# A change to a kernel

A Trainium2 kernel in raw Bass. Each change is traced through the code before it is run; then its result is given, and at the end why.

## The inputs

From the reference program:

~~~python
kernel_name = 'mk_flamingo_gated_d1_seqx_r4_4456f3'
~~~

The reference program's inputs, by name, type and shape:

~~~text
x: float32 [32, 112, 512]
ctx_512: float32 [32, 375, 128]
g_xattn: float32 [1]
g_ffn: float32 [1]
L0_xattn_Wq: float32 [2048, 512]
L0_xattn_w_kc_q: float32 [16, 128, 384]
L0_xattn_w_kc_kv: float32 [16, 128, 128]
L0_xattn_W_qr: float32 [16, 384, 64]
L0_xattn_W_kr: float32 [16, 128, 64]
L0_xattn_Wo: float32 [512, 2048]
L0_ffn_w1: float32 [2048, 512]
L0_ffn_w2: float32 [512, 2048]
~~~

## The kernel

This version passes the check below. Parts that the changes do not touch are left out, as marked.

~~~python
from contextlib import ExitStack
import numpy as np
import concourse.bass as bass
from concourse import mybir
F32 = mybir.dt.float32
BF16 = mybir.dt.bfloat16
F32R = mybir.dt.float32r
ALU = mybir.AluOpType
ACT = mybir.ActivationFunctionType
AX = mybir.AxisListType
P = 128
B, S, DM = 32, 112, 512
L, LJ = 375, 3
LP = L // LJ
H, K, DC, DQ, R = 16, 128, 128, 384, 64
HID = 2048
GB = 4
NG = B // GB
GT = GB * S
CH = 4
CW = CH * S
CPB = H // CH
NC = GB * CPB
KT = DM // P
HT = HID // P
# ... lines 26 to 43 left out
def program(nc, t):
    with ExitStack() as ctx:
        def sb(name, shape, dt=F32):
            return ctx.enter_context(nc.sbuf_tensor(name, shape, dt))
        ident = sb("ident", [P, P])
        gate_x = sb("gate_x", [P, 1])
        gate_f = sb("gate_f", [P, 1])
        bank = ctx.enter_context(nc.psum_tensor("bank", [P, 8, BANK], F32))
# ... lines 52 to 70 left out
        with ExitStack() as inner:
# ... lines 72 to 81 left out
            with ExitStack() as s:
                ffn(nc, t, w, s, ident, stat, rstd, root, halves, bank)
def rstd_steps(nc, dve, act_root, done, stat, halves, rstd, root):
    v, y, r = root[:, 0, :], root[:, 1, :], root[:, 2, :]
    for b in range(B):
        last = nc.vector.bn_aggr(stat[:, b, :], halves[:, b, :])
    last.then_inc(done, 1)
    dve.wait_ge(done, 1)
    nc.vector.tensor_scalar(v, stat[:, :, 1], EPS, None, ALU.add).then_inc(done, 1)
    dve.wait_ge(act_root, 1)
    nc.vector.reciprocal(r, y).then_inc(done, 1)
    dve.wait_ge(done, 3)
    nc.vector.tensor_tensor(r, v, r, ALU.mult).then_inc(done, 1)
    dve.wait_ge(done, 4)
    nc.vector.tensor_tensor(r, r, y, ALU.add).then_inc(done, 1)
    dve.wait_ge(done, 5)
    nc.vector.tensor_scalar(r, r, 0.5, None, ALU.mult).then_inc(done, 1)
    dve.wait_ge(done, 6)
    nc.vector.reciprocal(rstd[:, :], r).then_inc(done, 1)
    dve.wait_ge(done, 7)
def prepare(nc, t, w, s, ident, gate_x, gate_f, bank):
    def sb(name, shape, dt=F32):
        return s.enter_context(nc.sbuf_tensor(name, shape, dt))
    def sem(name):
        return s.enter_context(nc.semaphore(name))
# ... lines 107 to 111 left out
    kv_in = sb("kv_in", [P, 2, DC])
# ... lines 113 to 120 left out
    fixed_in, head_in = sem("fixed_in"), [sem("head_in0"), sem("head_in1")]
    x_got = [sem(f"x_got{i}") for i in range(GB)]
    stored, xT_kept = sem("wvo_stored"), sem("xT_kept")
    x_stat, x_step, x_rooted, normed, x_turned, x_high, x_read = (
        sem("x_stat"), sem("x_step"), sem("x_rooted"), sem("x_normed"), sem("x_turned"), sem("x_high"), sem("x_read"))
    turned, small_out, folded, head_done = sem("turned"), sem("small_out"), sem("folded"), sem("head_done")
    wq_high, wvo_high, kc_high, kc_done = sem("wq_high"), sem("wvo_high"), sem("kc_high"), sem("kc_done")
    wq_out, a_out, made = sem("wq_out"), sem("a_out"), sem("made")
# ... lines 129 to 131 left out
    def _(sp):
        sp.dma_start(ident[:, :], t["identity"][:, :]).then_inc(fixed_in, 16)
        sp.dma_start(gate_x[:, :], t["g_xattn"].rearrange("(a b) -> a b", a=1).to_broadcast((P, 1))).then_inc(fixed_in, 16)
        sp.dma_start(gate_f[:, :], t["g_ffn"].rearrange("(a b) -> a b", a=1).to_broadcast((P, 1))).then_inc(fixed_in, 16)
        def one(ap, h):
            return ap[bass.ds(h, 1), :, :].rearrange("a q r -> (a q) r")
        def load(hh, p):
# ... lines 139 to 156 left out
        for p in range(2):
            load(0, p)
        with sp.Fori(0, H // 2 - 1) as hh:
            for p in range(2):
                store(hh * 2 + p)
                load(hh + 1, p)
# ... lines 163 to 169 left out
    def _(pool):
# ... lines 171 to 173 left out
        pool.sem_inc(kc_done, 2)
        for b in range(GB):
            load_x(0, b)
        def body(hh, more):
            for p in range(2):
                h = hh * 2 + p
                high, low = (w["Wkq"][:, part, bass.ds(h, 1), :, :].rearrange("p a j q -> p (a j) q") for part in range(2))
                pool.wait_ge(head_in[p], (hh + 1) * (16 * HEAD_DMAS))
                nc.gpsimd.tensor_copy(high, kc_in[:, p, :, :]).then_inc(kc_high, 1)
                pool.wait_ge(kc_high, h + 1)
                nc.gpsimd.tensor_tensor(low, kc_in[:, p, :, :], high.bitcast(F32), ALU.subtract).then_inc(kc_done, 1)
            if more:
# ... lines 186 to 191 left out
    def _(pe):
        pe.wait_ge(fixed_in, 48)
        pe.sem_inc(head_done, 2)
        pe.sem_inc(x_turned, GB)
        with pe.Fori(0, H // 2) as hh:
            for p in range(2):
# ... lines 198 to 200 left out
                for i in range(KT):
                    mm = nc.tensor.transpose(bank[:, 0, i * P:(i + 1) * P], wq_in[:, p, i * P:(i + 1) * P], ident[:, :])
                mm.then_inc(turned, 1)
                for i in range(KT):
                    nc.tensor.transpose(bank[:, 1, i * P:(i + 1) * P], wo_in[:, p, i, :], ident[:, :])
                for j in range(3):
                    nc.tensor.transpose(bank[0:R, 2, j * P:(j + 1) * P], qr_in[:, p, j, :], ident[:, :])
                nc.tensor.transpose(bank[0:R, 2, DQ:DQ + P], kr_in[:, p, :], ident[:, :]).then_inc(turned, 1)
                pe.wait_ge(small_out, h * 2 + 2)
                pe.wait_ge(a_out, h + 1)
                for j in range(3):
                    mm = nc.tensor.matmul(bank[:, 3, j * P:(j + 1) * P], rT[:, p, j * P:(j + 1) * P], rT[:, p, DQ:DQ + P], start=True, stop=True)
                mm.then_inc(folded, 1)
                pe.wait_ge(made, h + 1)
                nc.tensor.matmul(bank[:, 4, :], kv_in[:, p, :], woT[:, :], start=True, stop=True).then_inc(head_done, 1)
            for b in range(GB):
# ... lines 217 to 219 left out
                for i in range(KT):
                    mm = nc.tensor.transpose(bank[:, 5 + b % 2, i * S:(i + 1) * S], rows[:, b, i * P:(i + 1) * P], ident[0:S, 0:S])
                mm.then_inc(x_turned, 1)
    def wqT(part, h):
        return w["WqT"][:, part, bass.ds(h, 1), :, :].rearrange("p a t k -> p (a t k)")
    @block.scalar
    def _(act):
# ... lines 227 to 229 left out
        act.sem_inc(stored, 16)
        act.sem_inc(xT_kept, 16)
        with act.Fori(0, H // 2) as hh:
            for p in range(2):
                h = hh * 2 + p
                act.wait_ge(turned, h * 2 + 1)
                nc.scalar.copy(wqT(0, h), bank[:, 0, :]).then_inc(wq_high, 1)
                act.wait_ge(folded, h + 1)
                nc.scalar.copy(w["A"][:, bass.ds(h, 1), :, :].rearrange("p a t k -> p (a t k)"), bank[:, 3, 0:DQ]).then_inc(a_out, 1)
                act.wait_ge(head_done, h + 3)
                act.wait_ge(stored, h * 16 + 16)
                nc.scalar.copy(wvo[:, 0, :], bank[:, 4, :]).then_inc(wvo_high, 1)
# ... lines 242 to 245 left out
            for b in range(GB):
                act.wait_ge(x_turned, hh * GB + (b + 1 + GB))
                nc.scalar.copy(xT[:, 0, :, b, :], bank[:, 5 + b % 2, 0:GT].rearrange("p (t s) -> p t s", t=KT)).then_inc(x_high, 1)
    @block.vector
    def _(dve):
        dve.sem_inc(wq_out, 1)
        dve.sem_inc(a_out, 1)
        dve.sem_inc(made, 1)
        dve.sem_inc(x_read, 2)
        with dve.Fori(0, H // 2) as hh:
            for p in range(2):
# ... lines 257 to 262 left out
                nc.vector.tensor_tensor(wqT(1, h), bank[:, 0, :], wqT(0, h).bitcast(F32), ALU.subtract).then_inc(wq_out, 1)
                dve.wait_ge(wvo_high, h + 1)
                nc.vector.tensor_tensor(wvo[:, 1, :], bank[:, 4, :], wvo[:, 0, :].bitcast(F32), ALU.subtract).then_inc(made, 1)
                if p == 0:
                    v, y, r = small[:, 0, :], small[:, 1, :], small[:, 2, :]
                    for b in range(GB):
                        dve.wait_ge(x_got[b], (hh + 1) * 16)
                        last = nc.vector.bn_stats(halves[:, b, :], rows[:, b, :])
                    last.then_inc(x_stat, 1)
                    dve.wait_ge(x_stat, hh + 1)
                    nc.vector.memset(v, EPS).then_inc(x_step, 1)
                    for b in range(GB):
                        last = nc.vector.bn_aggr(stat[:, b, :], halves[:, b, :])
                    last.then_inc(x_step, 1)
                    dve.wait_ge(x_step, hh * 8 + 2)
                    nc.vector.tensor_tensor(v, stat[:, :, 1], v, ALU.add).then_inc(x_step, 1)
            dve.wait_ge(x_rooted, hh + 1)
            nc.vector.reciprocal(r, y).then_inc(x_step, 1)
            dve.wait_ge(x_step, hh * 8 + 4)
            nc.vector.tensor_tensor(r, v, r, ALU.mult).then_inc(x_step, 1)
            dve.wait_ge(x_step, hh * 8 + 5)
            nc.vector.tensor_tensor(r, r, y, ALU.add).then_inc(x_step, 1)
            dve.wait_ge(x_step, hh * 8 + 6)
            nc.vector.tensor_scalar(r, r, 0.5, None, ALU.mult).then_inc(x_step, 1)
            dve.wait_ge(x_step, hh * 8 + 7)
            nc.vector.reciprocal(small[:, 3, :], r).then_inc(x_step, 1)
            dve.wait_ge(x_step, hh * 8 + 8)
            for b in range(GB):
                nc.vector.tensor_scalar(rows[:, b, :], rows[:, b, :], stat[:, b, 0:1], small[:, 3, b:b + 1],
                                        ALU.subtract, ALU.mult).then_inc(normed, 1)
            for b in range(GB):
                dve.wait_ge(x_high, hh * GB + (b + 1))
                nc.vector.tensor_tensor(xT[:, 1, :, b, :], bank[:, 5 + b % 2, 0:GT].rearrange("p (t s) -> p t s", t=KT),
                                        xT[:, 0, :, b, :].bitcast(F32), ALU.subtract).then_inc(x_read, 1)
def project(nc, t, w, s, bank):
    def sb(name, shape, dt=F32):
        return s.enter_context(nc.sbuf_tensor(name, shape, dt))
    def sem(name):
        return s.enter_context(nc.semaphore(name))
# ... lines 302 to 307 left out
    table_in, xnT_got = sem("table_in"), sem("xnT_got")
    kept = [sem("absorbed_kept0"), sem("absorbed_kept1")]
    q_made, q_high_ready, qT_ready, big_made, swap_ready, part_done = (
        sem("q_made"), sem("q_high_ready"), sem("qT_ready"), sem("big_made"), sem("swap_ready"), sem("part_done"))
    summed, eff_made, eff_ready = sem("rope_summed"), sem("eff_made"), sem("eff_ready")
# ... lines 313 to 326 left out
    def _(pool):
# ... lines 328 to 330 left out
        def body(g, more):
            for h in range(H):
                if more and h == H - 2:
# ... lines 334 to 336 left out
                for m, j in enumerate(ORDER):
                    pool.wait_ge(part_done, (g * H + h) * 3 + (m + 1))
                    nc.gpsimd.tensor_tensor(r[:, 0, j, :], r[:, 0, j, :], r[:, 1, j, :], ALU.add).then_inc(summed, 1)
# ... lines 340 to 344 left out
    def _(pe):
# ... lines 346 to 349 left out
        def xn(part, i):
            return xnT[:, part, i, :, :].rearrange("p b s -> p (b s)")
        def project_head(g, h):
# ... lines 353 to 355 left out
            for i in range(KT):
                mm = three(bank[:, 6, 0:GT], w["WqT"][:, 0, h, i, :], w["WqT"][:, 1, h, i, :], xn(0, i), xn(1, i),
                           i == 0, i == KT - 1)
            mm.then_inc(q_made, 1)
        def enlarge(g, h):
# ... lines 361 to 363 left out
            for j in range(3):
                mm = three(bank[:, 3 * (h % 2) + j, 0:GT], w["Wkq"][:, 0, h, j, :], w["Wkq"][:, 1, h, j, :],
                           q_high[:, h % 2, :], q_low[:, :], True, True)
            mm.then_inc(big_made, 1)
        def absorb(g, h):
            pe.wait_ge(eff_ready, g * H + (h + 1))
            for m, j in enumerate(ORDER):
                pe.wait_ge(summed, (g * H + h) * 3 + (m + 1))
                mm = nc.tensor.matmul(bank[:, 7, 0:GT], w["A"][:, h, j, :], rope[:, h % 2, 0, j, :], start=(m == 0), stop=(m == 2))
            mm.then_inc(eff_made, 1)
# ... lines 374 to 382 left out
    def _(act):
        act.sem_inc(eff_ready, 1)
        act.sem_inc(kept[0], 16)
        act.sem_inc(kept[1], 16)
        with act.Fori(0, NG) as g:
            for h in range(H + 3):
                if h < H:
# ... lines 390 to 392 left out
                    nc.scalar.copy(q_high[:, h % 2, :], bank[:, 6, 0:GT]).then_inc(q_high_ready, 1)
                if h >= 3:
# ... lines 395 to 397 left out
                    nc.scalar.copy(absorbed[:, k % 2, :], bank[:, 7, 0:GT]).then_inc(eff_ready, 1)
                if 1 <= h <= H:
                    k = h - 1
                    act.wait_ge(big_made, g * H + h)
                    nc.scalar.copy(rope[0:64, k % 2, 1, 1, :], bank[64:128, 3 * (k % 2) + 1, 0:GT])
                    nc.scalar.copy(rope[64:128, k % 2, 1, 1, :], bank[0:64, 3 * (k % 2) + 1, 0:GT]).then_inc(swap_ready, 1)
    @block.vector
    def _(dve):
        dve.sem_inc(qT_ready, 1)
        dve.wait_ge(table_in, 32)
        def table(tab, a, b, n):
            return tab[:, a:b, :].rearrange("p j (a s) -> p j a s", a=1).to_broadcast((P, n, GB, S))
        def rotate(g, h):
            big, r = bank[:, 3 * (h % 2):3 * (h % 2) + 3, 0:GT].rearrange("p j (b s) -> p j b s", b=GB), rope[:, h % 2, :, :, :]
            dve.wait_ge(big_made, g * H + (h + 1))
            if h >= 2:
                dve.wait_ge(eff_made, g * H + (h - 1))
            def part(kind, j, src, tab):
                return nc.vector.tensor_tensor(r[:, kind, j:j + 1, :].rearrange("p j (b s) -> p j b s", b=GB),
                                               src, table(tab, j, j + 1, 1), ALU.mult)
            part(0, 0, big[:, 0:1, :, :], cos_q)
            part(1, 0, big[:, 2:3, :, :], sin_q).then_inc(part_done, 1)
            part(0, 2, big[:, 2:3, :, :], cos_q)
            part(1, 2, big[:, 0:1, :, :], sin_q).then_inc(part_done, 1)
            dve.wait_ge(swap_ready, g * H + (h + 1))
            part(0, 1, big[:, 1:2, :, :], cos_q)
            part(1, 1, r[:, 1, 1:2, :].rearrange("p j (b s) -> p j b s", b=GB), sin_q).then_inc(part_done, 1)
        with dve.Fori(0, NG) as g:
            for h in range(H + 3):
                if h < H:
                    dve.wait_ge(q_high_ready, g * H + (h + 1))
                    if h >= 1:
                        dve.wait_ge(big_made, g * H + h)
                    nc.vector.tensor_tensor(q_low[:, :], bank[:, 6, 0:GT], q_high[:, h % 2, :].bitcast(F32), ALU.subtract).then_inc(qT_ready, 1)
                if 1 <= h <= H:
                    rotate(g, h - 1)
def attend(nc, t, w, s, ident, gate_x, halves, bank):
    def sb(name, shape, dt=F32):
        return s.enter_context(nc.sbuf_tensor(name, shape, dt))
    def sem(name):
# ... lines 438 to 471 stand in the diff
    x1_kept = [sem(f"xk{b}") for b in range(GB)]
    block = s.enter_context(nc.Block())
    def score_tiles(i):
# ... lines 475 to 486 stand in the diff
        with eng.Fori(0, NG - 1) as g:
            body(g, True)
        body(NG - 1, False)
    @block.sync
    def _(sp):
        def load_q(g, c):
            sp.dma_start(QC[:, c * CH:(c + 1) * CH, :, :].rearrange("p h b s -> p h (b s)"),
                         t["absorbed"][bass.ds(g * H + c * CH, CH), :, :].rearrange("h p c -> p h c")).then_inc(q_got[c], 16)
        def body(g, more):
            for b in range(GB):
                sp.wait_ge(x1_ready, g * GB + (b + 1))
                sp.dma_start(x_res[:, b, :], t["x"][bass.ds(g * GB + b, 1), :, :].rearrange(
                    "a s d -> (a s) d")).then_inc(res_got[b], 16)
            if more:
                for c in range(CPB):
                    sp.wait_ge(part_low, g * H + (c + 1) * CH)
                    load_q(g + 1, c)
            for b in range(GB):
                sp.wait_ge(x1_ready, g * GB + (b + 5))
                sp.dma_start(t["x1"][bass.ds(g * GB + b, 1), :, :].rearrange("a s d -> (a s) d"),
                             x1[:, b, :]).then_inc(x1_kept[b], 16)
        for tab, name in ((cos_k, "cos_k"), (sin_k, "sin_k")):
            sp.dma_start(tab[:, :, :], t[name][:, :, :]).then_inc(fixed_in, 16)
        for c in range(CPB):
            load_q(0, c)
        groups(sp, body)
        for q in range(GB):
            sp.wait_ge(x1_kept[q], 16 * (NG + 1))
    @block.gpsimd
    def _(pool):
        def load_kv(n):
            pool.dma_start(kv_raw[:, :, :], t["ctx_512"][bass.ds(n, 1), :, :].rearrange(
                "a (p j) d -> (a p) j d", j=LJ)).then_inc(kv_got, 16)
        def sines(n):
            pool.wait_ge(kv_got, n * 16 + 16)
# ... lines 522 to 534 stand in the diff
        def q_rest(g, i):
            pool.wait_ge(q_high, g * NC + (i + 1))
            nc.gpsimd.tensor_tensor(q_parts[:, i % 2, 1, :, :], chunk(i), q_parts[:, i % 2, 0, :, :].bitcast(F32),
                                    ALU.subtract).then_inc(q_ready, 1)
        def body(g, more):
# ... lines 540 to 575 stand in the diff
            pe.wait_ge(q_ready, g * NC + (i + 1))
# ... lines 577 to 583 stand in the diff
                c_high, c_low = (flat(q_parts[:, i % 2, part, :, :]) for part in range(2))
                nc.tensor.matmul(out, k_high, c_high, start=True, stop=False, skip_group_check=True)
                nc.tensor.matmul(out, k_high, c_low, start=False, stop=False, skip_group_check=True)
                mm = nc.tensor.matmul(out, k_low, c_high, start=False, stop=False, skip_group_check=True)
            mm.then_inc(scored, 1)
        def turn_max(g, i, more):
# ... lines 590 to 599 stand in the diff
        def add_shift(g, i):
            pe.wait_ge(shift_ready, g * NC + (i + 1))
            for j in range(LJ):
# ... lines 603 to 645 stand in the diff
                for m in range(KT):
                    high, low = (w["Wvo"][:, h, part, m * P:(m + 1) * P] for part in range(2))
                    c_high, c_low = (ctx_parts[:, h % 2, part, :] for part in range(2))
                    nc.tensor.matmul(bank[:, m, 0:GT], high, c_high, start=(h == 0), stop=False)
                    nc.tensor.matmul(bank[:, m, 0:GT], high, c_low, start=False, stop=False)
                    mm = nc.tensor.matmul(bank[:, m, 0:GT], low, c_high, start=False, stop=(h == H - 1))
                mm.then_inc(part_used, 1)
            mm = None
            pe.wait_ge(outT_ready, g * 2 + 2)
            for b in range(GB):
# ... lines 656 to 682 stand in the diff
        def body(g, more):
# ... lines 684 to 719 stand in the diff
        def low(g, h):
            dve.wait_ge(part_high, g * H + (h + 1))
            nc.vector.tensor_tensor(ctx_parts[:, h % 2, 1, :], QC[:, h, :, :].rearrange("p b s -> p (b s)"),
                                    ctx_parts[:, h % 2, 0, :].bitcast(F32), ALU.subtract).then_inc(part_low, 1)
        def kvT_rest(g, b):
# ... lines 725 to 765 stand in the diff
            nc.vector.tensor_copy(outT[:, 2:4, :], bank[:, 2:4, 0:GT]).then_inc(outT_ready, 1)
            for b in range(GB):
                n = g * GB + b
                dve.wait_ge(out_turned, n + 1)
                dve.wait_ge(res_got[b], g * 16 + 16)
                dve.wait_ge(x1_kept[b], g * 16 + 16)
                nc.vector.scalar_tensor_tensor(x1[:, b, :], bank[0:S, 4 + b, :], gate_x[0:S, :], x_res[:, b, :],
# ... lines 773 to 779 stand in the diff
    def sb(name, shape, dt=F32):
        return s.enter_context(nc.sbuf_tensor(name, shape, dt))
    def sem(name):
        return s.enter_context(nc.semaphore(name))
    IN = 4
    ident_b = sb("ident_b", [P, P], BF16)
    ones_f = sb("ones_f", [P, P])
    w_in = sb("w_in", [P, IN, HID])
    magnitude = sb("magnitude", [P, HID])
    low = sb("low", [P, 2, HID], BF16)
    tern = sb("tern", [P, 2, HID], BF16)
    total = sb("total", [P, IN, 1])
    scale = sb("scale", [P, IN, 3])
    diag = sb("diag", [P, 2, P])
    w_got = [sem(f"wg{i}") for i in range(IN)]
    summed, scale_step, low_ready, tern_ready, w_turned, w_out, row_made, row_out, ident_set = (
        sem("summed"), sem("scale_step"), sem("low_ready"), sem("tern_ready"), sem("w_turned"), sem("w_out"),
        sem("row_made"), sem("row_out"), sem("ident_set"))
    NT = KT + HT
    block = s.enter_context(nc.Block())
    def tile_of(n):
        return (HID if n < KT else DM), n % 2
    @block.sync
    def _(sp):
        for n in range(NT):
            width = tile_of(n)[0]
# ... lines 806 to 810 left out
    def _(pool):
        for n in range(NT):
# ... lines 813 to 816 left out
            nc.gpsimd.tensor_scalar(low[:, q, 0:width], w_in[:, n % IN, 0:width], scale[:, n % IN, 2:3], None,
                                    ALU.is_lt).then_inc(low_ready, 1)
    @block.vector
    def _(dve):
        nc.vector.memset(ones_f[:, :], 1.0)
        nc.vector.tensor_copy(ident_b[:, :], ident[:, :]).then_inc(ident_set, 1)
        for n in range(NT + 2):
            if n < NT:
                sc = scale[:, n % IN, :]
                dve.wait_ge(summed, n + 1)
                nc.vector.tensor_scalar(sc[:, 0:1], total[:, n % IN, :], 1.0 / tile_of(n)[0], 1e-5, ALU.mult, ALU.max).then_inc(scale_step, 1)
                dve.wait_ge(scale_step, 3 * n + 1)
                nc.vector.tensor_scalar(sc[:, 1:2], sc[:, 0:1], 0.5, None, ALU.mult).then_inc(scale_step, 1)
                nc.vector.tensor_scalar(sc[:, 2:3], sc[:, 0:1], -0.5, None, ALU.mult).then_inc(scale_step, 1)
            if 1 <= n <= NT:
# ... lines 832 to 835 left out
                nc.vector.tensor_scalar(diag[:, q, :], ident[:, :], scale[:, k % IN, 0:1], None, ALU.mult)
                dve.wait_ge(low_ready, k + 1)
                nc.vector.scalar_tensor_tensor(tern[:, q, 0:width], w_in[:, k % IN, 0:width], scale[:, k % IN, 1:2],
                                               low[:, q, 0:width], ALU.is_gt, ALU.subtract).then_inc(tern_ready, 1)
            if n >= 2:
# ... lines 841 to 843 left out
                if k < KT:
                    nc.vector.tensor_scalar(w["w2s"][:, k * P:(k + 1) * P], bank[:, 6 + q, 0:P], gate_f[:, :], None, ALU.mult).then_inc(row_out, 1)
# ... lines 846 to 848 left out
    def _(pe):
        pe.wait_ge(ident_set, 1)
        for n in range(NT):
# ... lines 852 to 860 left out
            nc.tensor.matmul(bank[:, 6 + q, 0:P], ones_f[:, :], diag[:, q, :], start=True, stop=True).then_inc(row_made, 1)
    @block.scalar
    def _(act):
        seen = 0
        for step in range(NT + 2):
# ... lines 866 to 878 left out
            if n < KT:
                for half in range(2):
                    last = nc.scalar.copy(w["w2T"][:, half * 8:half * 8 + 8, n * P:(n + 1) * P],
                                          bank[:, 3 * q + half, :].bitcast(BF16).rearrange("p (i c) -> p i c", c=P))
            else:
                m = n - KT
                last = nc.scalar.copy(w["w1T"][:, :, m * P:(m + 1) * P],
                                      bank[:, 3 * q, 0:BANK // 2].bitcast(BF16).rearrange("p (i c) -> p i c", c=P))
            last.then_inc(w_out, 1)
def ffn(nc, t, w, s, ident, stat, rstd, root, halves, bank):
    def sb(name, shape, dt=F32):
        return s.enter_context(nc.sbuf_tensor(name, shape, dt))
    def sem(name):
        return s.enter_context(nc.semaphore(name))
    RING = 4
# ... lines 894 to 903 left out
    shift = sb("ln_shift", [S, B])
    z = sb("z", [S, 2, DM])
    low = sb("minus_magic", [P, 1])
    x_got = [sem(f"f_xg{i}") for i in range(RING)]
    kept = [sem(f"f_k{i}") for i in range(RING)]
    root_done, root_step, shift_ready = sem("f_root_done"), sem("f_root_step"), sem("f_shift")
    y_ready, y_step, y_quant, y_turned, yT_ready = (
        sem("y_ready"), sem("y_step"), sem("y_quant"), sem("y_turned"), sem("yT_ready"))
    hid_made, hid_ready, gelu_done, h_maxed, h_step, h_quant, h_turned, hT_even, hT_odd = (
        sem("hid_made"), sem("hid_ready"), sem("gelu_done"), sem("h_maxed"), sem("h_step"), sem("h_quant"),
        sem("h_turned"), sem("hT_even"), sem("hT_odd"))
    z_made, z_ready, out_ready = sem("z_made"), sem("z_ready"), sem("out_ready")
# ... lines 916 to 932 left out
    def chunk(q):
        return slice(q * BANK, (q + 1) * BANK)
# ... lines 935 to 951 left out
    def _(pool):
        pool.sem_inc(out_ready, 4)
        for q in range(RING):
            pool.sem_inc(kept[q], 16)
        def step(i, o):
            n, r = tile(i, o - 1), (o - 1) % RING
            if n is not None:
                pool.wait_ge(z_ready, n + 2)
                pool.wait_ge(kept[r], turn(i, o - 1) * 16)
                nc.gpsimd.tensor_tensor(out[:, r, :], z[:, (o - 1) % 2, :], x1[:, r, :], ALU.add).then_inc(out_ready, 1)
        pipeline(pool, step)
    @block.vector
    def _(dve):
        nc.vector.memset(low[:, :], -MAGIC).then_inc(shift_ready, 1)
        dve.sem_inc(yT_ready, 1)
        dve.sem_inc(hid_ready, 4)
        dve.sem_inc(hT_even, 1)
        dve.sem_inc(z_ready, 1)
        rstd_steps(nc, dve, root_done, root_step, stat, halves, rstd, root)
        nc.vector.scalar_tensor_tensor(shift[:, :], stat[:, :, 0], -1.0, rstd[:, :], ALU.mult, ALU.mult).then_inc(shift_ready, 1)
        def made(b, bo, q):
            dve.wait_ge(hid_made, b * NQ + (q + 1))
            nc.vector.scalar_tensor_tensor(hid[:, bo % 2, chunk(q)], bank[0:S, q, :], top[:, bo % RING, 1:2],
                                           w["w1s"][0:S, chunk(q)], ALU.mult, ALU.mult).then_inc(hid_ready, 1)
        def maxed(b, bo, q):
            dve.wait_ge(gelu_done, b * NQ + (q + 1))
            nc.vector.tensor_reduce(h_top[:, bo % RING, q:q + 1], hid[:, bo % 2, chunk(q)], AX.X, ALU.max,
                                    apply_absolute_value=True).then_inc(h_maxed, 1)
        def turned(c, co, q):
            dve.wait_ge(h_turned, c * NQ + (q + 1))
            nc.vector.tensor_scalar(hT[:, co % 2, 4 * q:4 * q + 4, :], bank[:, 4, 0:GT].rearrange("p (i s) -> p i s", i=4),
                                    MAGIC, None, ALU.subtract).then_inc(hT_even, 1)
        def step(i, o):
# ... lines 985 to 995 left out
            if a is not None:
                m = top[:, ao % RING, :]
                dve.wait_ge(y_ready, a + 1)
                nc.vector.tensor_reduce(m[:, 0:1], y[:, ao % 2, :], AX.X, ALU.max, apply_absolute_value=True).then_inc(y_step, 1)
                dve.wait_ge(y_step, a * 3 + 1)
                nc.vector.tensor_scalar(m[:, 1:2], m[:, 0:1], 1e-5, 1.0 / 127.0, ALU.max, ALU.mult).then_inc(y_step, 1)
                dve.wait_ge(y_step, a * 3 + 2)
                nc.vector.reciprocal(m[:, 2:3], m[:, 1:2]).then_inc(y_step, 1)
            if b is not None:
# ... lines 1005 to 1009 left out
                nc.vector.tensor_reduce(m[:, 4:5], m[:, 0:4], AX.X, ALU.max).then_inc(h_step, 1)
                dve.wait_ge(h_step, b * 3 + 1)
                nc.vector.tensor_scalar(m[:, 5:6], m[:, 4:5], 1e-5, 1.0 / 127.0, ALU.max, ALU.mult).then_inc(h_step, 1)
                dve.wait_ge(h_step, b * 3 + 2)
                nc.vector.reciprocal(m[:, 6:7], m[:, 5:6]).then_inc(h_step, 1)
            if c is not None:
                turned(c, co, 2)
            if a is not None:
                dve.wait_ge(y_turned, a + 1)
                nc.vector.tensor_scalar(yT[:, ao % 2, :, :], bank[:, 6, 0:GT].rearrange("p (i s) -> p i s", i=KT),
                                        MAGIC, None, ALU.subtract).then_inc(yT_ready, 1)
            if d is not None:
                dve.wait_ge(z_made, d + 1)
                dve.wait_ge(out_ready, d + 3)
                nc.vector.scalar_tensor_tensor(z[:, do % 2, :], bank[0:S, 7, :], h_top[:, do % RING, 5:6], w["w2s"][0:S, :],
                                               ALU.mult, ALU.mult).then_inc(z_ready, 1)
        pipeline(dve, step)
    @block.scalar
    def _(act):
        act.sem_inc(hT_odd, 1)
        act.wait_ge(root_step, 2)
        nc.scalar.activation(root[:, 1, :], root[:, 0, :], ACT.Sqrt).then_inc(root_done, 1)
        act.wait_ge(shift_ready, 2)
        def quant(c, co, q):
            if q == 0:
                act.wait_ge(h_step, c * 3 + 3)
            part = hid[:, co % 2, chunk(q)]
            nc.scalar.activation(part, part, ACT.Copy, bias=MAGIC, scale=h_top[:, co % RING, 6:7]).then_inc(h_quant, 1)
        def gelu(b, bo, q):
            act.wait_ge(hid_ready, b * NQ + (q + 5))
            part = hid[:, bo % 2, chunk(q)]
            nc.scalar.activation(part, part, ACT.Gelu_apprx_tanh).then_inc(gelu_done, 1)
        def turned(c, co, q):
            act.wait_ge(h_turned, c * NQ + (q + 1))
            nc.scalar.activation(hT[:, co % 2, 4 * q:4 * q + 4, :], bank[:, 5, 0:GT].rearrange("p (i s) -> p i s", i=4),
                                 ACT.Identity, bias=low[:, :]).then_inc(hT_odd, 1)
        def step(i, o):
# ... lines 1047 to 1050 left out
            for q in range(NQ):
# ... lines 1052 to 1055 left out
                if q == 1 and a is not None:
                    act.wait_ge(x_got[ao % RING], turn(i, ao) * 16)
                    nc.scalar.activation(y[:, ao % 2, :], x1[:, ao % RING, :], ACT.Identity, bias=shift[:, bass.ds(a, 1)],
                                         scale=rstd[:, bass.ds(a, 1)]).then_inc(y_ready, 1)
                if q == 2 and c is not None:
                    turned(c, co, 1)
            if a is not None:
                act.wait_ge(y_step, a * 3 + 3)
                nc.scalar.activation(y_q[:, ao % 2, :], y[:, ao % 2, :], ACT.Copy, bias=MAGIC,
                                     scale=top[:, ao % RING, 2:3]).then_inc(y_quant, 1)
# ... lines 1066 to 1069 left out
    def _(pe):
        def first(i, o, b, q):
# ... lines 1072 to 1074 left out
            for k in range(KT):
                mm = nc.tensor.matmul(bank[0:S, q, :], yT[:, o % 2, k, :], w["w1T"][:, k, chunk(q)],
                                      start=(k == 0), stop=(k == KT - 1))
            mm.then_inc(hid_made, 1)
        def turn_hid(i, o, c, q):
            pe.wait_ge(h_quant, c * NQ + (q + 1))
            pe.wait_ge(hT_odd if q % 2 else hT_even, c * 2 + (q // 2 + 1))
            for k in range(4):
                mm = nc.tensor.transpose(bank[:, 4 + q % 2, k * S:(k + 1) * S],
                                         hid[:, o % 2, (4 * q + k) * P:(4 * q + k + 1) * P], ident[0:S, 0:S])
            mm.then_inc(h_turned, 1)
        def second(i, o, d, q):
# ... lines 1087 to 1090 left out
            for k in range(4 * q, 4 * q + 4):
                mm = nc.tensor.matmul(bank[0:S, 7, :], hT[:, o % 2, k, :], w["w2T"][:, k, :], start=(k == 0), stop=(k == HT - 1))
            if q == NQ - 1:
                mm.then_inc(z_made, 1)
        def step(i, o):
# ... lines 1096 to 1110 left out
            if a is not None:
                pe.wait_ge(y_quant, a + 1)
                pe.wait_ge(yT_ready, a + 1)
                for k in range(KT):
                    mm = nc.tensor.transpose(bank[:, 6, k * S:(k + 1) * S], y_q[:, o % 2, k * P:(k + 1) * P], ident[0:S, 0:S])
                mm.then_inc(y_turned, 1)
# ... lines 1117 to 1138 left out
~~~

## The check

Each version is built for the chip and then run in the instruction-level simulator with its race detector on. The run must end, and the outputs must be finite and agree with the reference within bounds. A version can fail by a data race, a semaphore race, a deadlock, NaN or inf, wrong values, a read of memory that it has not written, or a refusal by the build. The simulator fills memory that was never written with NaN and refuses most reads of bytes that still belong to an earlier tile.

## Change 1, to the kernel above

~~~diff
--- before.py
+++ after.py
@@ -438,34 +438,31 @@
         return s.enter_context(nc.semaphore(name))
     cos_k, sin_k = sb("cos_k_sb", [LP, LJ, DC]), sb("sin_k_sb", [LP, LJ, DC])
     ones_b = sb("ones_b", [P, P], BF16)
-    ones_f = sb("a_ones_f", [P, P])
-    ones_r = sb("ones_r", [LP, P], F32R)
     QC = sb("QC", [P, H, GB, S])
     ctx_parts = sb("ctx_parts", [P, 2, 2, GT], F32R)
     outT = sb("outT", [P, KT, GT])
     q_parts = sb("q_parts", [P, 2, 2, CH, S], F32R)
     kv_raw = sb("kv_raw", [LP, LJ, DC])
     kv_tmp = sb("kv_tmp", [LP, LJ, DC])
-    kv_rot = sb("kv_rot", [LP, LJ, DC])
-    kv_parts = sb("kv_parts", [LP, 2, 2, LJ, DC], F32R)
+    kv_sb = sb("kv_sb", [LP, 2, LJ, DC + 1])
     kvT_parts = sb("kvT_parts", [P, 2, 2, LJ, LP], F32R)
     top3 = sb("top3", [LP, 2, CH, S])
     neg_max = sb("neg_max", [S, 2, CH])
     shift = sb("shift", [S, 2, CH, S], BF16)
-    probs = sb("probs", [LP, LJ, CW])
-    p_parts = sb("p_parts", [LP, 2, 2, LJ, CW], F32R)
-    r_sum = sb("r_sum", [P, 2, CW])
+    probs = sb("probs", [LP, 2, LJ, CW])
+    ctx_n = sb("ctx_n", [S, 2, CH // 2, DC])
+    r_sum = sb("r_sum", [S, 2, CH // 2])
     x_res = sb("x_res", [S, GB, DM])
     x1 = sb("x1_rows", [S, GB, DM])
     fixed_in, wvo_got, ones_set = sem("fixed_in2"), sem("wvo_got"), sem("ones_set")
     q_got = [sem(f"q_got{c}") for c in range(CPB)]
     q_high, q_ready = sem("q_part_high"), sem("q_part_ready")
-    kv_got, kv_step, kv_ready, kv_high, kv_low = sem("kv_got"), sem("kv_step"), sem("kv_ready"), sem("kv_high"), sem("kv_low")
+    kv_got, kv_step, kv_ready = sem("kv_got"), sem("kv_step"), sem("kv_ready")
     kv_turned, kvT_high, kvT_ready = sem("kv_turned"), sem("kvT_high"), sem("kvT_ready")
     scored, top3_ready, top3_turned, max_ready, shift_ready, shifted = (
         sem("scored"), sem("top3_ready"), sem("top3_turned"), sem("max_ready"), sem("shift_ready"), sem("shifted"))
-    exp_done, p_high, p_low, sums_made, sum_read, ctx_made, ctx_ready = (
-        sem("exp_done"), sem("p_high"), sem("p_low"), sem("sums_made"), sem("sum_read"), sem("ctx_made"), sem("ctx_ready"))
+    probs_ready, ctx_made, sum_read, ctx_ready, ctx_turned, ctxT_ready = (
+        sem("probs_ready"), sem("ctx_made"), sem("sum_read"), sem("ctx_ready"), sem("ctx_turned"), sem("ctxT_ready"))
     part_high, part_low, part_used = sem("part_high"), sem("part_low"), sem("part_used")
     out_made, outT_ready, out_turned, x1_ready = sem("out_made"), sem("outT_ready"), sem("out_turned"), sem("x1_ready")
     res_got = [sem(f"rg{b}") for b in range(GB)]
@@ -475,12 +472,17 @@
         return bank[0:LP, 3 * (i % 2):3 * (i % 2) + LJ, 0:CW]
     top3_T = bank[0:S, 7, 0:CH * P].rearrange("p (u l) -> p u l", u=CH)[:, :, 0:LP]
     kvT_out = bank[:, 7, 0:L].rearrange("p (j l) -> p j l", j=LJ)
+    ctx_out = bank[0:S, 6, 0:(CH // 2) * (DC + 1)].rearrange("p (u c) -> p u c", c=DC + 1)
+    CREDIT = 2 * CPB
     TURN = CPB - 2
     def next_batch(i, more, step):
         return i < NC and i % CPB == step and (i < NC - CPB or more)
     def chunk(i):
         b, h = i // CPB, CH * (i % CPB)
         return QC[:, h:h + CH, b, :]
+    def halves_of(i, e):
+        b, h = i // CPB, CH * (i % CPB) + e * (CH // 2)
+        return QC[:, h:h + CH // 2, b, :]
     def flat(ap):
         return ap.rearrange("p u s -> p (u s)")
     def groups(eng, body):
@@ -522,13 +524,13 @@
             half = DC // 2
             nc.gpsimd.tensor_tensor(kv_tmp[:, :, 0:half], kv_raw[:, :, half:DC], sin_k[:, :, 0:half], ALU.mult)
             nc.gpsimd.tensor_tensor(kv_tmp[:, :, half:DC], kv_raw[:, :, 0:half], sin_k[:, :, half:DC], ALU.mult).then_inc(kv_step, 1)
-        def cosines(n, load):
+        def cosines(n, q, load, wait=True):
             pool.wait_ge(kv_step, n * 2 + 1)
             nc.gpsimd.tensor_tensor(kv_raw[:, :, :], kv_raw[:, :, :], cos_k[:, :, :], ALU.mult).then_inc(kv_step, 1)
             pool.wait_ge(kv_step, n * 2 + 2)
-            pool.wait_ge(kv_turned, n + 1)
-            pool.wait_ge(kv_low, n + 1)
-            nc.gpsimd.tensor_tensor(kv_rot[:, :, :], kv_raw[:, :, :], kv_tmp[:, :, :], ALU.add).then_inc(kv_ready, 1)
+            if wait:
+                pool.wait_ge(ctx_made, n * CREDIT)
+            nc.gpsimd.tensor_tensor(kv_sb[:, q, :, 0:DC], kv_raw[:, :, :], kv_tmp[:, :, :], ALU.add).then_inc(kv_ready, 1)
             if load:
                 pool.wait_ge(kv_ready, n + 1)
                 load_kv(n + 1)
@@ -540,36 +542,28 @@
             for i in range(NC + 1):
                 if i + 1 < NC:
                     q_rest(g, i + 1)
-                if i >= 1:
-                    k = i - 1
-                    for j in range(LJ):
-                        pool.wait_ge(p_high, (g * NC + k) * LJ + (j + 1))
-                        nc.gpsimd.tensor_tensor(p_parts[:, k % 2, 1, j, :], probs[:, j, :],
-                                                p_parts[:, k % 2, 0, j, :].bitcast(F32), ALU.subtract).then_inc(p_low, 1)
                 if next_batch(i, more, 0):
                     sines(g * GB + (i // CPB + 1))
                 if next_batch(i, more, 1):
-                    cosines(g * GB + (i // CPB + 1), more or i // CPB < GB - 2)
+                    cosines(g * GB + (i // CPB + 1), (i // CPB + 1) % 2, more or i // CPB < GB - 2)
             if more:
                 q_rest(g + 1, 0)
         load_kv(0)
         for h in range(0, H, 4):
             pool.dma_start(w["Wvo"][:, h:h + 4, :, :], t["wvo"][h:h + 4].rearrange("h p k d -> p h k d")).then_inc(wvo_got, 16)
         pool.wait_ge(fixed_in, 32)
-        pool.sem_inc(kv_turned, 1)
-        pool.sem_inc(kv_low, 1)
-        pool.sem_inc(p_low, LJ)
+        nc.gpsimd.memset(kv_sb[:, :, :, DC:DC + 1], 1.0).then_inc(ones_set, 1)
         sines(0)
-        cosines(0, True)
+        cosines(0, 0, True, wait=False)
         q_rest(0, 0)
         groups(pool, body)
     @block.tensor
     def _(pe):
-        pe.sem_inc(ctx_made, 2)
+        pe.sem_inc(ctx_made, CREDIT)
         def turn_kv(g, b):
             pe.wait_ge(kv_ready, g * GB + (b + 1))
             for j in range(LJ):
-                mm = nc.tensor.transpose(kvT_out[:, j, :], kv_rot[:, j, :], ident[0:LP, 0:LP])
+                mm = nc.tensor.transpose(kvT_out[:, j, :], kv_sb[:, b % 2, j, 0:DC], ident[0:LP, 0:LP])
             mm.then_inc(kv_turned, 1)
         def score(g, i):
             b, c = i // CPB, i % CPB
@@ -577,7 +571,7 @@
             if c == 0:
                 pe.wait_ge(kvT_ready, g * GB + (b + 1))
             if i >= 2:
-                pe.wait_ge(exp_done, (g * NC + (i - 1)) * LJ)
+                pe.wait_ge(probs_ready, g * NC + (i - 1))
             for j in range(LJ):
                 out = score_tiles(i)[:, j, :]
                 k_high, k_low = (kvT_parts[:, b % 2, part, j, :] for part in range(2))
@@ -590,10 +584,8 @@
             if i == 0:
                 pe.wait_ge(x1_ready, g * GB + GB)
             pe.wait_ge(top3_ready, g * NC + (i + 1))
-            if i >= 2:
-                pe.wait_ge(sum_read, g * NC + (i - 1))
-            if next_batch(i, more, TURN):
-                pe.wait_ge(kvT_ready, g * GB + (i // CPB + 2))
+            if i >= 3:
+                pe.wait_ge(ctxT_ready, g * (2 * NC) + (2 * i - 4))
             for u in range(CH):
                 mm = nc.tensor.transpose(top3_T[:, u, :], top3[:, i % 2, u, :], ident[0:LP, 0:LP])
             mm.then_inc(top3_turned, 1)
@@ -603,43 +595,45 @@
                 mm = nc.tensor.matmul(score_tiles(i)[:, j, :], ones_b[0:S, 0:LP], flat(shift[:, i % 2, :, :]),
                                       start=False, stop=True, skip_group_check=True)
             mm.then_inc(shifted, 1)
-        def sums(g, i):
-            pe.wait_ge(p_low, (g * NC + (i + 1)) * LJ + LJ)
-            if i >= 1:
-                pe.wait_ge(sum_read, g * NC + i)
-            pe.wait_ge(max_ready, g * NC + min(i + 2, NC))
-            for part in range(2):
+        def context(g, i, e):
+            pe.wait_ge(probs_ready, g * NC + (i + 1))
+            if 2 * i + e:
+                pe.wait_ge(ctx_ready, g * (2 * NC) + (2 * i + e))
+            for u in range(CH // 2):
+                a = (e * (CH // 2) + u) * S
                 for j in range(LJ):
-                    mm = nc.tensor.matmul(bank[:, 7, 0:CW], ones_r[:, :], p_parts[:, i % 2, part, j, :],
-                                          start=(part == 0 and j == 0), stop=(part == 1 and j == LJ - 1))
-            mm.then_inc(sums_made, 1)
-        def context(g, i):
-            b = i // CPB
-            if i % CPB == 0:
-                pe.wait_ge(kv_low, g * GB + (b + 2))
-            if i >= 1:
-                pe.wait_ge(ctx_ready, g * NC + i)
-            for j in range(LJ):
-                k_high, k_low = (kv_parts[:, b % 2, part, j, :] for part in range(2))
-                p_hi, p_lo = (p_parts[:, i % 2, part, j, :] for part in range(2))
-                nc.tensor.matmul(bank[:, 6, 0:CW], k_high, p_hi, start=(j == 0), stop=False)
-                nc.tensor.matmul(bank[:, 6, 0:CW], k_high, p_lo, start=False, stop=False)
-                mm = nc.tensor.matmul(bank[:, 6, 0:CW], k_low, p_hi, start=False, stop=(j == LJ - 1))
+                    mm = nc.tensor.matmul(ctx_out[:, u, :], probs[:, i % 2, j, a:a + S], kv_sb[:, (i // CPB) % 2, j, :],
+                                          start=(j == 0), stop=(j == LJ - 1), skip_group_check=True)
             mm.then_inc(ctx_made, 1)
+        def turn_context(g, i, e):
+            n = 2 * i + e
+            pe.wait_ge(ctx_ready, g * (2 * NC) + (n + 1))
+            if n:
+                pe.wait_ge(ctxT_ready, g * (2 * NC) + n)
+            for u in range(CH // 2):
+                mm = nc.tensor.transpose(bank[:, 7, u * S:(u + 1) * S], ctx_n[:, e, u, :], ident[0:S, 0:S])
+            mm.then_inc(ctx_turned, 1)
         def body(g, more):
-            for i in range(NC + 2):
+            for i in range(NC + 3):
                 if i < NC:
                     score(g, i)
+                if i >= 3:
+                    pe.wait_ge(max_ready, g * NC + min(i, NC))
+                    turn_context(g, i - 3, 1)
                 if 1 <= i <= NC:
                     add_shift(g, i - 1)
-                if i >= 2:
-                    sums(g, i - 2)
-                    context(g, i - 2)
-                if next_batch(i, more, TURN):
-                    pe.wait_ge(sum_read, g * NC + (i - 1))
-                    turn_kv(g, i // CPB + 1)
+                if 2 <= i < NC + 2:
+                    context(g, i - 2, 0)
                 if i < NC:
                     turn_max(g, i, more)
+                if 2 <= i < NC + 2:
+                    context(g, i - 2, 1)
+                pe.wait_ge(max_ready, g * NC + min(i + 1, NC))
+                if next_batch(i, more, TURN):
+                    turn_kv(g, i // CPB + 1)
+                    pe.wait_ge(kvT_ready, g * GB + (i // CPB + 2))
+                if 2 <= i < NC + 2:
+                    turn_context(g, i - 2, 0)
             pe.wait_ge(wvo_got, 16 * (H // 4))
             for h in range(H):
                 pe.wait_ge(part_low, g * H + (h + 1))
@@ -656,27 +650,33 @@
                 for m in range(KT):
                     mm = nc.tensor.transpose(bank[0:S, 4 + b, m * P:(m + 1) * P], outT[:, m, b * S:(b + 1) * S], ident[:, :])
                 mm.then_inc(out_turned, 1)
-        pe.wait_ge(ones_set, 3)
+        pe.wait_ge(ones_set, 1)
         turn_kv(0, 0)
         groups(pe, body)
     @block.scalar
     def _(act):
         def kvT_lead(g, b):
-            act.wait_ge(kv_turned, g * GB + (b + 2))
+            act.wait_ge(kv_turned, g * GB + (b + 1))
             nc.scalar.copy(kvT_parts[:, b % 2, 0, :, :], kvT_out).then_inc(kvT_high, 1)
-        def kv_lead(g, b):
-            act.wait_ge(kv_ready, g * GB + (b + 1))
-            if b:
-                act.wait_ge(ctx_made, g * NC + (CPB * (b - 1) + 2))
-            nc.scalar.copy(kv_parts[:, b % 2, 0, :, :], kv_rot[:, :, :]).then_inc(kv_high, 1)
         def q_lead(g, i):
             if i < CPB:
                 act.wait_ge(q_got[i], g * 16 + 16)
             if i >= 2:
                 act.wait_ge(scored, g * NC + (i - 1))
             nc.scalar.copy(q_parts[:, i % 2, 0, :, :], chunk(i)).then_inc(q_high, 1)
+        def norm_context(g, i, e):
+            n = 2 * i + e
+            act.wait_ge(sum_read, g * (2 * NC) + (n + 1))
+            if n >= 2:
+                act.wait_ge(ctx_turned, g * (2 * NC) + (n - 1))
+            for u in range(CH // 2):
+                last = nc.scalar.activation(ctx_n[:, e, u, :], ctx_out[:, u, 0:DC], ACT.Copy, scale=r_sum[:, e, u:u + 1])
+            last.then_inc(ctx_ready, 1)
+        def copy_context(g, i, e):
+            act.wait_ge(ctx_turned, g * (2 * NC) + (2 * i + e + 1))
+            nc.scalar.copy(halves_of(i, e), bank[:, 7, 0:(CH // 2) * S].rearrange("p (h s) -> p h s", h=CH // 2)).then_inc(ctxT_ready, 1)
         def high(g, h):
-            act.wait_ge(ctx_ready, g * NC + (NC - CPB + h // CH + 1))
+            act.wait_ge(ctxT_ready, g * (2 * NC) + (2 * (NC - CPB) + h // (CH // 2) + 1))
             if h >= 2:
                 act.wait_ge(part_used, g * H + (h - 1))
             nc.scalar.copy(ctx_parts[:, h % 2, 0, :], QC[:, h, :, :].rearrange("p b s -> p (b s)")).then_inc(part_high, 1)
@@ -684,36 +684,34 @@
             for i in range(NC + 2):
                 if i + 1 < NC:
                     q_lead(g, i + 1)
+                if i >= 3:
+                    copy_context(g, i - 3, 1)
                 if 1 <= i <= NC:
                     k = i - 1
                     act.wait_ge(shifted, g * NC + (k + 1))
-                    act.wait_ge(ctx_made, g * NC + (k + 1))
-                    for j in range(LJ):
-                        act.wait_ge(p_low, (g * NC + k) * LJ + (j + 1))
-                        nc.scalar.activation(probs[:, j, :], score_tiles(k)[:, j, :], ACT.Exp).then_inc(exp_done, 1)
-                        act.wait_ge(exp_done, (g * NC + k) * LJ + (j + 1))
-                        nc.scalar.copy(p_parts[:, k % 2, 0, j, :], probs[:, j, :]).then_inc(p_high, 1)
+                    act.wait_ge(ctx_made, (g * NC + k) * 2 + (CREDIT - 2))
+                    nc.scalar.activation(probs[:, k % 2, :, :], score_tiles(k), ACT.Exp).then_inc(probs_ready, 1)
+                if 2 <= i < NC + 2:
+                    norm_context(g, i - 2, 0)
+                    norm_context(g, i - 2, 1)
                 if next_batch(i, more, TURN):
-                    kv_lead(g, i // CPB + 1)
                     kvT_lead(g, i // CPB + 1)
-                if i >= NC:
-                    high(g, i - NC)
+                if 2 <= i < NC + 2:
+                    copy_context(g, i - 2, 0)
+                if i > NC:
+                    high(g, i - NC - 1)
             for h in range(2, H):
                 high(g, h)
             if more:
                 q_lead(g + 1, 0)
             act.wait_ge(part_used, g * H + H)
             nc.scalar.copy(outT[:, 0:2, :], bank[:, 0:2, 0:GT]).then_inc(outT_ready, 1)
-        kv_lead(0, 0)
         kvT_lead(0, 0)
         q_lead(0, 0)
         groups(act, body)
     @block.vector
     def _(dve):
-        nc.vector.memset(ones_b[:, :], 1.0).then_inc(ones_set, 1)
-        nc.vector.memset(ones_f[:, :], 1.0).then_inc(ones_set, 1)
-        dve.wait_ge(ones_set, 2)
-        nc.vector.tensor_copy(ones_r[:, :], ones_f[0:LP, :]).then_inc(ones_set, 1)
+        nc.vector.memset(ones_b[:, :], 1.0)
         dve.sem_inc(x1_ready, 4)
         for b in range(GB):
             dve.sem_inc(x1_kept[b], 16)
@@ -725,41 +723,33 @@
             dve.wait_ge(kvT_high, g * GB + (b + 1))
             nc.vector.tensor_tensor(kvT_parts[:, b % 2, 1, :, :], kvT_out, kvT_parts[:, b % 2, 0, :, :].bitcast(F32),
                                     ALU.subtract).then_inc(kvT_ready, 1)
-        def kv_rest(g, b):
-            dve.wait_ge(kv_high, g * GB + (b + 1))
-            nc.vector.tensor_tensor(kv_parts[:, b % 2, 1, :, :], kv_rot[:, :, :], kv_parts[:, b % 2, 0, :, :].bitcast(F32),
-                                    ALU.subtract).then_inc(kv_low, 1)
+        def invert(g, i, e):
+            dve.wait_ge(ctx_made, g * (2 * NC) + (2 * i + e + 1 + CREDIT))
+            nc.vector.reciprocal(r_sum[:, e, :], ctx_out[:, :, DC]).then_inc(sum_read, 1)
         def body(g, more):
             for i in range(NC + 2):
-                if 1 <= i <= NC:
-                    k = i - 1
-                    dve.wait_ge(top3_turned, g * NC + (k + 1))
-                    nc.vector.tensor_reduce(neg_max[:, k % 2, :], top3_T, AX.X, ALU.max, negate=True).then_inc(max_ready, 1)
-                    dve.wait_ge(max_ready, g * NC + (k + 1))
-                    if k >= 2:
-                        dve.wait_ge(shifted, g * NC + (k - 1))
-                    nc.vector.tensor_tensor(
-                        shift[:, k % 2, :, :], ident[0:S, 0:S].rearrange("p (a s) -> p a s", a=1).to_broadcast((S, CH, S)),
-                        neg_max[:, k % 2, :].rearrange("p (u a) -> p u a", a=1).to_broadcast((S, CH, S)),
-                        ALU.mult).then_inc(shift_ready, 1)
                 if i < NC:
                     dve.wait_ge(scored, g * NC + (i + 1))
                     nc.vector.tensor_reduce(flat(top3[:, i % 2, :, :]), score_tiles(i).rearrange("p j c -> p c j"),
                                             AX.X, ALU.max).then_inc(top3_ready, 1)
-                if i == NC + 1:
-                    low(g, 0)
-                    low(g, 1)
                 if i >= 2:
-                    k = i - 2
-                    dve.wait_ge(sums_made, g * NC + (k + 1))
-                    nc.vector.reciprocal(r_sum[:, k % 2, :], bank[:, 7, 0:CW]).then_inc(sum_read, 1)
-                    dve.wait_ge(ctx_made, g * NC + (k + 3))
-                    dve.wait_ge(sum_read, g * NC + (k + 1))
-                    nc.vector.tensor_tensor(chunk(k), bank[:, 6, 0:CW].rearrange("p (h s) -> p h s", h=CH),
-                                            r_sum[:, k % 2, :].rearrange("p (h s) -> p h s", h=CH), ALU.mult).then_inc(ctx_ready, 1)
+                    invert(g, i - 2, 0)
+                if i < NC:
+                    dve.wait_ge(top3_turned, g * NC + (i + 1))
+                    nc.vector.tensor_reduce(neg_max[:, i % 2, :], top3_T, AX.X, ALU.max, negate=True).then_inc(max_ready, 1)
+                    dve.wait_ge(max_ready, g * NC + (i + 1))
+                    if i >= 2:
+                        dve.wait_ge(shifted, g * NC + (i - 1))
+                    nc.vector.tensor_tensor(
+                        shift[:, i % 2, :, :], ident[0:S, 0:S].rearrange("p (a s) -> p a s", a=1).to_broadcast((S, CH, S)),
+                        neg_max[:, i % 2, :].rearrange("p (u a) -> p u a", a=1).to_broadcast((S, CH, S)),
+                        ALU.mult).then_inc(shift_ready, 1)
+                if i >= 2:
+                    invert(g, i - 2, 1)
                 if next_batch(i, more, TURN):
-                    kv_rest(g, i // CPB + 1)
                     kvT_rest(g, i // CPB + 1)
+            for h in range(2):
+                low(g, h)
             for h in range(2, H):
                 low(g, h)
             dve.wait_ge(part_used, g * H + H)
@@ -773,7 +763,6 @@
                                                ALU.mult, ALU.add).then_inc(x1_ready, 1)
                 dve.wait_ge(x1_ready, n + 5)
                 nc.vector.bn_stats(halves[:, bass.ds(n, 1), :].rearrange("p a c -> p (a c)"), x1[:, b, :])
-        kv_rest(0, 0)
         kvT_rest(0, 0)
         groups(dve, body)
 def quantise(nc, t, w, s, ident, gate_f, bank):
~~~

### Trace

1. Hunks in order.
- Hunk 1, buffers and semaphores: `ones_f`, `ones_r`, `kv_rot`, `kv_parts`, `p_parts` go. `kv_sb` [125,2,3,129] and `ctx_n` [112,2,2,128] come. `probs` gets two slots and `r_sum` shrinks. `kv_high/low`, `p_high/low`, `sums_made`, `exp_done` go; `probs_ready`, `ctx_turned`, `ctxT_ready` come.
- Hunk 2: `ctx_out` in bank 6 (2 x 129 columns), `CREDIT = 8`, `halves_of`.
- Hunks 3 and 4, Pool: `cosines` writes `kv_sb` slot q behind `ctx_made`; the p_low work goes; a ones column is set.
- Hunks 4 to 7, PE: `ctx_made` is seeded 8; `context` has two halves; `turn_context` writes bank 7; the loop becomes `range(NC + 3)`; `ones_set` is awaited at 1.
- Hunks 7 and 8, ACT: `norm_context` and `copy_context` come; `high` waits on `ctxT_ready`; the loop stays `range(NC + 2)`.
- Hunks 8 to 10, DVE: `invert` replaces the reciprocal and multiply; the loop order changes; `kv_rest` goes.

2. Space and operands. Removed per partition: `p_parts` 21504 B, `kv_parts` 6144, `kv_rot` 1536, and more. Added: `probs` +5376, `kv_sb` 3096, `ctx_n` 2048. The sum falls. The matmul has stationary `probs[..., a:a+S]` (125 x 112) and moving `kv_sb[..., j, :]` (125 x 129), both F32, with output 112 x 129. `ctx_out` takes 258 of the 512 fp32 columns of bank 6. Pool touches only SBUF. These are legal.

3. Do the two groups in bank 6 hurt each other? u=0 runs j=0..2 with start at j=0, and then u=1 starts. The Trainium skill's PSUM page says a starting matmul clears bits over the bank and leaves the data, and u=0 is already complete by then. No loss.

4. Ones. `nc.gpsimd.memset(kv_sb[:, :, :, DC:DC + 1], 1.0).then_inc(ones_set, 1)` precedes `pe.wait_ge(ones_set, 1)`. `ones_b` has lost its increment, but PE reads it only after `shift_ready`, from a later instruction of the DVE, whose queue the skill calls strict FIFO. A completion edge from the memset itself is carried by DVE's order alone. This stays a small residual.

5. `kv_sb` reuse. `pool.wait_ge(ctx_made, n * CREDIT)`: for n=2 it needs 16 = 8 seeded + 8 contexts, which are batch 0's 4 chunks x 2 halves. Slot 0 is free by then. For n=4 (g=1, b=0) it needs 32 = 8 + 24, so batches 0 to 2 are done and slot 0 was batch 2's. Closed.

6. `probs` reuse. ACT waits `ctx_made` at 2k + 6. For k=2 it needs 10 = 8 + 2, so context(0,0) and (0,1) are done and slot 0 is free. `score(i)` writes the score banks after `probs_ready` reaches i-1, meaning exp(i-2) is done. Closed.

7. Bank 6 readers. `context` n waits `ctx_ready >= n`; `norm_context` waits `sum_read >= n+1`, so DVE's reciprocal and ACT's read are ordered and precede the next PE write. At a group start, `turn_max(0)` holds PE at `x1_ready`, and context comes at i=2. No conflict shown.

8. Bank 7, in PE step i=3: `turn_context(0,1)` waits `ctxT_ready` 1; `turn_max(3)` waits `2*3-4 = 2`, so copies n=0 and n=1 are done. `max_ready` 4 is awaited before `turn_context(1,0)`. At i=2, `turn_kv` follows `max_ready` 3 and `kvT_ready` is awaited before `turn_context(0,0)`. Writers and readers alternate.

9. Does the middle trip circulate? At i=5, ACT does copy(2,1), exp(4), norm(3,0), norm(3,1), copy(3,0). PE does score(5), turn_context(2,1), add_shift(4), context(3,0), turn_max(5), context(3,1), turn_context(3,0). turn_max(5) wants `ctxT_ready` 6, and copy(2,1) is the sixth copy, the first of them in this ACT step. DVE does max(5) between invert(3,0) and invert(3,1). Each wait has an earlier source.

10. Last trips of group 0, with NC=16. PE runs i=0..18 and ACT runs i=0..17 (`for i in range(NC + 2)`). Which copies does ACT make? `if i >= 3: copy_context(g, i - 3, 1)` at i=17 gives (14,1), and `if 2 <= i < NC + 2: copy_context(g, i - 2, 0)` gives (15,0). (15,1) would need i=18. After the loop come only `high`, `q_lead` and `outT`, so no line calls `copy_context(g, 15, 1)`. The total is 16 + 15 = 31 increments of `ctxT_ready`, not 32.

11. Is 32 awaited? In `high`: `g * (2 * NC) + (2 * (NC - CPB) + h // (CH // 2) + 1)` = 24 + h//2 + 1. For h=14 it is 24 + 7 + 1 = 32. `ctxT_ready` is raised only by `copy_context` on ACT in the printed lines, and ACT itself is the waiter. It stands at 31 for good, and no seed is printed for it.

12. The same trip count touches `high` too: `if i > NC: high(g, i - NC - 1)` runs only at i=17, giving high(0). The tail loop starts at h=2, so high(1) never runs. Does that stop things earlier? PE at i=18 runs `turn_context(15,1)`, needing `ctxT_ready` 31, which is met, and then waits for `part_low` 1, which low(0) gives. `part_used` 1 lets high(2) run, since `ctxT_ready` 26 is met. This makes `part_high` 2, so DVE's `low(g,1)` passes on high(2)'s increment and reads `ctx_parts[:, 1, 0, :]`, which attend has not written.

13. What lies there? The slot may hold bytes of earlier stages' tensors, since these stages reuse SBUF through their own ExitStacks; the layout lines are partly left out. So finite stale numbers or NaN are both possible here. The counts continue: high(h) needs `part_used` h-1, PE's head h-2 needs `part_low` h-1, and `low(h-2)` needs `part_high` h-1, which high(0), high(2)..high(h-1) supply. Progress runs through high(13) and reaches high(14).

14. There ACT blocks at `ctxT_ready >= 32`. `part_high` stays at 13, `low(13)` wants 14, PE wants `part_low` 14, and `outT_ready` and `x1_ready` never come. SP's `x1` stores wait too, so the run cannot end.

15. Weighing. The hang at high(14) of group 0 is certain on every schedule. The stale read in low(1) comes earlier in time, but whether it is reported depends on what those bytes hold. Steps 4 to 9 show no memory race ahead of these. The forecast is a deadlock in attend's first group, with the unwritten-slot read (or NaN from it) as the alternative.

Verdict before the run: it deadlocks (chance of passing: 2 in 100).

### Result

The version read memory that it had not written, or went out of bounds.

~~~text
RuntimeError: Attempt to read data for sbuf tensor ctx_parts (id: 42) accessed memory that's potentially conflicting with
  - Wkq (line 54, 
~~~

## Trying a fix

Step 12 found this fault: `low(g, 1)` reads a `ctx_parts` slot that `high(g, 1)` never filled. The message names `ctx_parts` (id 42) against `Wkq` (line 54) and is cut there. The ACT loop needs its trip 18, which also makes the `copy_context` missing in step 10.

~~~diff
--- before.py
+++ after.py
@@ -682,5 +682,5 @@
             nc.scalar.copy(ctx_parts[:, h % 2, 0, :], QC[:, h, :, :].rearrange("p b s -> p (b s)")).then_inc(part_high, 1)
         def body(g, more):
-            for i in range(NC + 2):
+            for i in range(NC + 3):
                 if i + 1 < NC:
                     q_lead(g, i + 1)
~~~

Trip 18 adds `copy_context(g, 15, 1)` and `high(g, 1)`. Then `ctxT_ready` reaches 32 per group, and `part_high` counts heads in order. PE's trip 18 needs only 31 copies to produce the last transpose, so no cycle arises. The other ACT parts are guarded against i=18. No space is added. What remains is a fault hidden behind the first, such as the lost `ones_b` increment or fp32 accuracy; the printed waits show none. Chance of passing: 90 in 100.

The patched version passed the check.

The run confirms that the ACT trip count was the fault and that the order of the waits holds once i = 18 exists; the patched version was not run on a chip. The patch cures both the missing write and the missing copy. It adds no waits but those inside the two calls that were missing, and it gives up no part of the change. The run did not test the hunks one by one, and the printed lines show no other place to mend.

## Why change 1 failed

The rule that decides the case comes from the check: the simulator refuses most reads of bytes that still belong to an earlier tile, and this read is one of them. That the unfilled slot shares bytes with `Wkq` is known from the message alone, since the line that allocates `Wkq` is left out. Before the change, `if i >= NC: high(g, i - NC)` issued high(0) and high(1) within the same `range(NC + 2)`, and the tail took over at h = 2.

The hang is a second fault with its own rule: a wait for at least a count never passes when all the increments that exist add up to less than that.

A chip would be harmed by the code's own logic: head 1's high part would be stale, and ACT would later wait for ever at high(14). Neither was run on a chip.

The trace in hindsight. Steps 12 and 13 reached the cause. Step 13 then treated the outcome as depending on the bytes ("finite stale numbers or NaN are both possible"), and step 15 said that its report "depends on what those bytes hold" and ranked the hang first because it is "certain on every schedule". Step 1 also numbers some hunks one too low: PE's lines run to hunk 8, ACT's stand in hunks 8 and 9, and DVE's in hunks 9 to 11.

The stale read is just as certain: in the printed code high(2) is the only source of `part_high` 2 in group 0, and `part_high` must reach 13 before high(14) is met. The check sets no condition on the value of bytes that belong to an earlier tile, so the refusal comes before the hang.

The hang is a real second fault in the failing version: 31 increments against 32. The patched version does not have it, since i = 18 issues the missing copy.

To carry over. When a software-pipelined loop gains a stage, recount every engine's trip count against the highest index its guarded steps need. A counting semaphore can be met by a later increment, so ask which slot that increment wrote; a refused stale read counts before a later hang.
